# A change to a kernel

A Trainium2 kernel in raw Bass. Each change is traced through the code before it is run; then its result is given, and at the end why.

## The inputs

From the reference program:

~~~python
kernel_name = 'mk_early_fusion_d1_tok_img512_r4_7e329e'
~~~

The reference program's inputs, by name, type and shape:

~~~text
x: float32 [8, 1, 128, 128]
txt: float32 [8, 128, 128]
L0_tok_W1_w: float32 [128, 256]
L0_tok_W1_b: float32 [128]
L0_tok_W1_sw: float32 [128, 256]
L0_tok_W1_sb: float32 [128]
L0_tok_W2_w: float32 [128, 256]
L0_tok_W2_b: float32 [128]
L0_tok_W2_sw: float32 [128, 256]
L0_tok_W2_sb: float32 [128]
L0_tok_W3_w: float32 [128, 128]
L0_tok_W3_b: float32 [128]
L0_tok_eps_in1: float32 [256]
L0_tok_eps_out1: float32 [128]
L0_tok_eps_in2: float32 [256]
L0_tok_eps_out2: float32 [128]
L0_attn_Wq: float32 [128, 256]
L0_attn_bq: float32 [256]
L0_attn_Wk: float32 [128, 256]
L0_attn_bk: float32 [256]
L0_attn_Wv: float32 [128, 128]
L0_attn_bv: float32 [128]
L0_ffn_gate_w: float32 [8, 128]
L0_ffn_w1: float32 [8, 512, 128]
L0_ffn_w2: float32 [8, 128, 512]
L0_ffn_w3: float32 [8, 512, 128]
L0_ffn_sw1: float32 [512, 128]
L0_ffn_sw2: float32 [128, 512]
~~~

## The kernel

This version passes the check below. Parts that the changes do not touch are left out, as marked.

~~~python
import math
import numpy as np
import concourse.bass as bass
from concourse import mybir
from contextlib import ExitStack
B, IMG_SIDE, PATCH = 8, 128, 16
SIDE = IMG_SIDE // PATCH
N_IMG, N_TXT = SIDE * SIDE, 128
SEQ = N_IMG + N_TXT
D = 128
T = B * SEQ // 128
PAIRS = B // 2
TJ = 3
PT = TJ * 128
HEADS, DH = 8, 16
HS = 2 * HEADS
HSC = 8
# ... lines 18 to 23 left out
NPART = 3
# ... lines 25 to 47 left out
def build_kernel(nc, xT, txt, wn, npack, rows, wpack, cpack, w13, w2, out):
# ... lines 49 to 58 left out
    with ctx:
# ... lines 60 to 63 left out
        bank = [ctx.enter_context(nc.psum_tensor(f"bank{i}", [128, 512], F32)) for i in range(8)]
# ... lines 65 to 124 left out
        mx_r = sb("mx_r", [128, TJ, HSC])
        mx_s = sb("mx_s", [128, 2, TJ, NPART, HSC], BF16)
        mx_p = sb("mx_p", [NPART * HSC, 2, PT], BF16)
        GH = TJ * HEADS // 2
        p_ring = sb("p_ring", [128, 2, GH, 2, SEQ])
# ... lines 130 to 178 left out
        assert spaces["stack"][1] <= 2 * SF and spaces["exp"][1] <= 2 * GH * 2 * SEQ
        ld_x, ld_wn, ld_rows, ld_wp, ld_c, ld_np = [sem(f"ld_{n}") for n in ("x", "wn", "rows", "wp", "c", "np")]
        ld_txt = [sem("ld_txt0"), sem("ld_txt1")]
        cast_done = sem("cast_done")
        wq_done = sem("wq_done")
        hi0_done, r1_done, mid0_done, mid1_done = [sem(n) for n in ("hi0_done", "r1_done", "mid0_done", "mid1_done")]
        w_ld, w_cp = sem("w_ld"), sem("w_cp")
        dve_step, pool_step = sem("dve_step"), sem("pool_step")
        diag_done, eo_mm = sem("diag_done"), sem("eo_mm")
        noisy = sem("noisy")
        tok_mm = sem("tok_mm")
        gm_done = sem("gm_done")
        ex_done = sem("ex_done")
        act_done = sem("act_done")
        h_mm = sem("h_mm")
        hn_ready, hn_act = sem("hn_ready"), sem("hn_act")
        lnb_done = sem("lnb_done")
        tr_done = sem("tr_done")
        hnT_done = sem("hnT_done")
        bq_done = sem("bq_done")
        misc_ready, misc0_ready = sem("misc_ready"), sem("misc0_ready")
        out_read = sem("out_read")
        f_done = sem("f_done")
        hi_done = sem("hi_done")
        split_done = [sem(f"split_done{i}") for i in range(NF)]
        part_ld = [[sem(f"part_ld{i}{c}") for c in range(2)] for i in range(NST)]
        stack_ld = [[sem(f"stack_ld{i}{c}") for c in range(2)] for i in range(NST)]
        max_ld = [[sem(f"max_ld{i}{c}") for c in range(2)] for i in range(NST)]
        init_done = sem("init_done")
        ones_done = sem("ones_done")
        v_done = sem("v_done")
        s_ready, s_max = sem("s_ready"), sem("s_max")
        mx_evac, mx_split = sem("mx_evac"), sem("mx_split")
        st_ready, exp_done = sem("st_ready"), sem("exp_done")
        av_done, av_free = sem("av_done"), [sem("av_free0"), sem("av_free1")]
        lg_mm, oh_done, rank_mm, et_done = [sem(n) for n in ("lg_mm", "oh_done", "rank_mm", "et_done")]
        lane_mm, lane_no_done, lane_done, lanes_pool, lanes_dve, tile_done, inv_mm = [sem(n) for n in (
            "lane_mm", "lane_no_done", "lane_done", "lanes_pool", "lanes_dve", "tile_done", "inv_mm")]
        zero_done, rows_st = sem("zero_done"), sem("rows_st")
        sh_mm, sh_act, sh_y, sh_add = [sem(n) for n in ("sh_mm", "sh_act", "sh_y", "sh_add")]
        x_ld = [sem(f"x_ld{i}") for i in range(SLOT_TILES)]
        x_tr, x_cp, up_a, up_b, silu_done, gated, y_mm, y_cp = [sem(n) for n in (
            "x_tr", "x_cp", "up_a", "up_b", "silu_done", "gated", "y_mm", "y_cp")]
        id_done, out_id, base_st = sem("id_done"), sem("out_id"), sem("base_st")
        based = [sem(f"based{i}") for i in range(NSEP)]
        stored = [sem(f"stored{i}") for i in range(NY)]
        INIT = 3
        CASTS = 3
        STACK_DMAS = len(Q_COPIES) + len(K_COPIES)
        def proj_items(p):
            return [("proj", p, n) for n in range(5)]
        PROJ0_BANKS = (6, 7, 0, 1)
        misc_order = [("proj", 0, 4)] + proj_items(1) + [("max", 0, 0)]
        for p in range(PAIRS):
            ahead = proj_items(p + 2) if p + 2 < PAIRS else []
            misc_order += ahead[0:2] + [("max", p, 1)] + ahead[2:5]
            misc_order += [("hnT", 0, 0), ("hnT", 0, 1)] if p + 1 == PAIRS else []
            outs = [("out", p - 1, j) for j in range(TJ)] if p >= 1 else []
            misc_order += outs[0:1] + ([("max", p + 1, 0)] if p + 1 < PAIRS else []) + outs[1:]
        LAST_OUT = (0, 2, 1)
        misc_order += [("out", PAIRS - 1, 0), ("hnT", 0, 2), ("out", PAIRS - 1, 1), ("out", PAIRS - 1, 2), ("hnT", 0, 3)]
        misc_no = {item: n for n, item in enumerate(misc_order)}
        SH_BANKS = (0, 2, 3, 4, 5)
        last_bank = 6 + misc_no[("hnT", 0, 3)] % 2
        SY_BANKS = (13 - last_bank, last_bank, 0)
        UP_BANKS, XT_BANK, Y_BANKS, RANK_BANK = ((2, 3), (4, 5)), 1, (6, 7), 1
        def mbank(item):
            return bank[6 + misc_no[item] % 2]
        def evacuated(item):
            kind, p, n = item
            if kind == "proj":
                return (f_done, 4 * (p - 1) + n + 1) if n < 4 else (v_done, p + 1)
            if kind == "hnT":
                return hnT_done, copies(PAIRS + n)
            return (mx_evac, 2 * p + n + 1) if kind == "max" else (out_read, TJ * p + n + 1)
        ORDER = (0, 2, 1)
        def batches(j):
            return {0: [(0, 128, 0)], 1: [(0, SHALF, 0), (SHALF, 128 - SHALF, 1)], 2: [(0, 128, 1)]}[j]
        def copies(n):
            return n + 2
        block = ctx.enter_context(nc.Block())
        @block.sync
        def _(sp):
            h_txt = h[:, :, :].rearrange("p (a j) d -> p a j d", j=TJ)
            txt_v = txt.rearrange("(a j) n d -> n a j d", j=2)
            sp.dma_start(np_sb[:, :], npack).then_inc(ld_np, 16)
            sp.dma_start(c_sb[:, :], cpack).then_inc(ld_c, 16)
            sp.dma_start(wn_sb, wn).then_inc(ld_wn, 16)
            for j in range(2):
                sp.dma_start(h[:, 2 * j, :], txt[j, :, :]).then_inc(ld_txt[0], 16)
            sp.dma_start(rows_sb[:, :, :], rows.to_broadcast([128, 2, 128])).then_inc(ld_rows, 16)
            for j in range(2):
                sp.dma_start(h_txt[:, 1:PAIRS, 2 * j, :], txt_v[:, 1:PAIRS, j, :]).then_inc(ld_txt[1], 16)
            def ones_rows(b):
                v = k_st[b][SROWS:SROWS + NPART, :, :].rearrange("p g t -> p (g t)").rearrange("p (a c) -> p a c", c=128)
                o = ones_b[SROWS:SROWS + NPART, :].rearrange("p (a c) -> p a c", a=1).to_broadcast([NPART, HS * PT // 128, 128])
                sp.dma_start(v, o).then_inc(ones_done, 16)
            def gather_pair0():
                for part in range(NPART):
                    for m, st, order in ((0, q_st[0], Q_PARTS), (1, k_st[0], K_PARTS)):
                        if part < 2:
                            sp.wait_ge((hi0_done, mid0_done)[part], m + 1)
                        else:
                            sp.wait_ge(split_done[m], 1)
                        j = order.index(part)
                        sp.dma_start(st[16 * j:16 * (j + 1), 0:HSC, :].rearrange("p g t -> p (g t)"), parts[:, m, part, :]).then_inc(part_ld[0][0], 16)
            def gather_parts(p, ch):
                b = p % NST
                if p >= NST:
                    sp.wait_ge(st_ready, TJ * HEADS * (p - NST + 1))
                for m, st, order in ((0, q_st[b], Q_PARTS), (1, k_st[b], K_PARTS)):
                    r = 4 * p + 2 * ch + m
                    sp.wait_ge(split_done[r % NF], r // NF + 1)
                    for j, part in enumerate(order[0:NPART]):
                        sp.dma_start(st[16 * j:16 * (j + 1), HSC * ch:HSC * (ch + 1), :].rearrange("p g t -> p (g t)"),
                                     parts[:, r % NF, part, :]).then_inc(part_ld[b][ch], 16)
            def copy_blocks(p, ch):
                b = p % NST
                sp.wait_ge(part_ld[b][ch], 16 * 2 * NPART * (p // NST + 1))
                for st, copies in ((q_st[b], Q_COPIES), (k_st[b], K_COPIES)):
                    for to, at, n in copies:
                        sp.dma_start(st[to:to + n, HSC * ch:HSC * (ch + 1), :], st[at:at + n, HSC * ch:HSC * (ch + 1), :]).then_inc(stack_ld[b][ch], 16)
# ... lines 301 to 308 left out
            for p in range(1, PAIRS):
                for ch in range(2):
                    gather_parts(p, ch)
                    copy_blocks(p, ch)
# ... lines 313 to 340 left out
        def _(pool):
            steps = [0]
            def link(ins):
                steps[0] += 1
                ins.then_inc(pool_step, 1)
                pool.wait_ge(pool_step, steps[0])
# ... lines 347 to 352 left out
            def split(r):
# ... lines 354 to 356 left out
                link(pool.tensor_tensor(r1[:, :], f, pr[:, 0, :], ALU.subtract))
                link(pool.tensor_scalar(pr[:, 1, :], r1[:, :], 1.0, 0.0, ALU.mult, ALU.add))
                pool.tensor_tensor(pr[:, 2, :], r1[:, :], pr[:, 1, :], ALU.subtract).then_inc(split_done[r % NF], 1)
# ... lines 360 to 365 left out
            for r in (2, 3):
# ... lines 367 to 370 left out
                pool.tensor_tensor(pr[:, 2, :], f, pr[:, 1, :], ALU.subtract).then_inc(split_done[r], 1)
# ... lines 372 to 378 left out
            def gather(dst, src, t, done):
                pool.indirect_dma_start(out=dst, out_offset=None, in_=src, in_offset=bass.IndirectOffsetOnAxis(ap=id_u[:, t:t + 1], axis=0),
# ... lines 381 to 401 left out
        def _(act):
# ... lines 403 to 420 left out
            def copy_hnT(n):
# ... lines 422 to 426 left out
                src = mbank(("hnT", 0, n - PAIRS)) if n >= PAIRS else bank[(5, 4)[n % 2]]
                act.activation(hnT[:, c:c + PT], src[:, 0:PT], ACT.Copy).then_inc(hnT_done, 1)
# ... lines 429 to 443 left out
            def evac_proj(p, n):
                r = 4 * p + n
                item = ("proj", p, n)
                act.wait_ge(misc_ready, misc_no[item] + 1)
                act.wait_ge(part_ld[(p - 1) % NST][n // 2], 16 * 2 * NPART * ((p - 1) // NST + 1))
                for dst, done in ((parts[:, r % NF, 0, :], hi_done), (f_ring[:, r % NF, :], f_done)):
                    act.activation(dst, mbank(item)[:, 0:PT], ACT.Identity, bias=bias_of(n)).then_inc(done, 1)
            def evac_max(p, ch):
                item = ("max", p, ch)
                act.wait_ge(misc_ready, misc_no[item] + 1)
                if p >= 1:
                    act.wait_ge(max_ld[(p - 1) % NST][ch], 16 * ((p - 1) // NST + 1))
                act.activation(mx_p[:, ch, :], mbank(item)[0:NPART * HSC, 0:PT], ACT.Copy).then_inc(mx_evac, 1)
                act.wait_ge(mx_evac, 2 * p + ch + 1)
                if p >= NST:
                    act.wait_ge(st_ready, TJ * HEADS * (p - NST + 1))
                act.dma_start(q_st[p % NST][SROWS:SROWS + NPART, HSC * ch:HSC * (ch + 1), :].rearrange("p g t -> p (g t)"), mx_p[:, ch, :])\
                    .then_inc(max_ld[p % NST][ch], 16)
            def exp(p, hd, i):
                g = TJ * (HEADS * p + hd) + i
                act.wait_ge(st_ready, g + 1)
                half = g // GH
                if half >= 2:
                    act.wait_ge(av_done, 3 * (half - 1))
                act.activation(p_ring[:, half % 2, TJ * (hd % 4) + ORDER[i], :, :], bank[2 + g % 2][:, 0:2 * SEQ].rearrange("p (s q) -> p s q", s=2),
                               ACT.Exp).then_inc(exp_done, 1)
            def evac_av(half, bb):
                act.wait_ge(av_done, 3 * (half + 1))
                if half >= 2 and half % 2 == 0 and bb == 0:
                    act.wait_ge(misc_ready, misc_no[("out", half // 2 - 1, TJ - 1)] + 1)
                act.activation(oT[:, half % 2, :, SEQ * bb:SEQ * (bb + 1)],
                               bank[4 + bb][:, 0:2 * SEQ].rearrange("p (s q) -> p s q", s=2), ACT.Copy).then_inc(av_free[bb], 1)
            exp_gate(0)
            act.wait_ge(ld_wp, 16)
            act.activation(wq_s[:, :], W("wq"), ACT.Copy, scale=DH ** -0.5).then_inc(wq_done, 1)
            copy_hnT0_txt()
            copy_hnT0_img()
            act.wait_ge(bq_done, 1)
            hi0(0)
            hi0(1)
            mid0(0)
            mid0(1)
            hi0(2)
            hi0(3)
            exp_gate(1)
            for part in range(NPART):
                gather_second(part)
            normalise(LN_TEXT, 1)
            copy_hnT(1)
            for n in range(4):
                evac_proj(1, n)
            normalise(LN_LAST, 2)
            evac_max(0, 0)
            copy_hnT(2)
            copy_hnT(3)
            for p in range(PAIRS):
                for hd in range(HEADS):
                    half = 2 * p + hd // 4
                    exp(p, hd, 0)
                    if hd in (1, 2) and p + 2 < PAIRS:
                        evac_proj(p + 2, 2 * hd - 1)
                    if hd % 4 == 3 and half >= 1:
                        evac_av(half - 1, 0)
                    exp(p, hd, 1)
                    if hd == 1:
                        evac_max(p, 1)
                    if hd % 4 == 3 and half >= 1:
                        evac_av(half - 1, 1)
                    exp(p, hd, 2)
                    if hd in (0, 1) and p + 2 < PAIRS:
                        evac_proj(p + 2, 2 * hd)
                    if hd == 5 and p + 1 < PAIRS:
                        evac_max(p + 1, 0)
                    if hd in (3, 4) and p == PAIRS - 1:
                        copy_hnT(PAIRS + hd - 3)
            evac_av(2 * PAIRS - 1, 0)
            evac_av(2 * PAIRS - 1, 1)
            copy_hnT(PAIRS + 2)
            def gelu(k):
                act.wait_ge(sh_mm, k + 1)
                tc, ic = divmod(k, IC)
                act.activation(a_sh[:, tc, ic, :], bank[SH_BANKS[k % 5]][:, :], ACT.Gelu).then_inc(sh_act, 1)
            for k in range(6):
                gelu(k)
            copy_hnT(PAIRS + 3)
            for k in range(6, 3 * IC):
                gelu(k)
            def silu(t):
                act.wait_ge(up_a, t + 1)
                if t >= 2:
                    act.wait_ge(gated, t - 1)
                act.activation(sA[:, t % 2, :], bank[UP_BANKS[0][t % 2]][:, :], ACT.Silu).then_inc(silu_done, 1)
            def take_weights(t):
                if t >= NW:
                    act.wait_ge(up_b, t - NW + 1)
                e = act.value_load(et_i[0:1, t:t + 1], min_val=0, max_val=E - 1)
                act.activation(w13_now[t % NW].rearrange("p m i -> p (m i)"), w13_sb[:, bass.ds(e, 1), :, :].rearrange("p a m i -> p (a m i)"), ACT.Copy)\
                    .then_inc(w_cp, 1)
            act.wait_ge(w_ld, 16 * 12)
            act.wait_ge(et_done, 1)
            take_weights(0)
            take_weights(1)
            for t in range(SLOT_TILES):
                silu(t)
                if t + 2 < SLOT_TILES:
                    take_weights(t + 2)
        @block.vector
        def _(dve):
            steps = [0]
            def link(ins):
                steps[0] += 1
                ins.then_inc(dve_step, 1)
                dve.wait_ge(dve_step, steps[0])
            def rsqrt_steps(y, v, u):
                yield dve.tensor_scalar(y.bitcast(I32), v.bitcast(I32), -0.5, float(0x5F3759DF), ALU.mult, ALU.add)
                for _ in range(3):
                    yield dve.tensor_tensor(u, v, y, ALU.mult)
                    yield dve.scalar_tensor_tensor(u, u, -0.5, y, ALU.mult, ALU.mult)
                    yield dve.scalar_tensor_tensor(y, u, 1.5, y, ALU.add, ALU.mult)
            def rsqrt(y, v, u):
                for ins in rsqrt_steps(y, v, u):
                    link(ins)
            link(dve.memset(mv[:, :, :], 1.0))
            dve.wait_ge(ld_np, 16)
# ... lines 568 to 587 left out
            def ln_apply(ts):
                for t in ts:
                    dve.tensor_scalar(hn[:, t, 0:D], h[:, t, :], mv[:, t, 0:1], rstd[:, t:t + 1], ALU.subtract, ALU.mult)\
# ... lines 591 to 606 left out
                c = (GROUPS[0], REST)[i]
                n = c.stop - c.start
                dve.wait_ge(tok_mm, 2 * i + 1)
                dve.tensor_scalar(gm[:, c], bank[2 * i][:, 0:n], bn_[:, 0:1], 20.0, ALU.add, ALU.min).then_inc(gm_done, 1)
            def tok_bank(i, m):
                at = GROUPS[i].start - (REST.start if i else 0)
                return bank[2 * (i > 0) + m][:, at:at + GROUPS[i].stop - GROUPS[i].start]
            def inner_in(i):
                c = GROUPS[i]
                dve.wait_ge(tok_mm, 4 if i else 2)
                link(dve.tensor_scalar(inner[:, c], tok_bank(i, 1), bn_[:, 1:2], None, ALU.add))
            def mish_a(i):
                c = GROUPS[i]
                dve.wait_ge(ex_done, 2 if i else 1)
                link(dve.scalar_tensor_tensor(mu[:, c], ex[:, c], 2.0, ex[:, c], ALU.add, ALU.mult))
                link(dve.tensor_scalar(mr[:, c], mu[:, c], 2.0, None, ALU.add))
                dve.scalar_tensor_tensor(inner[:, c], tok_bank(i, 0), bn_[:, 0:1], inner[:, c], ALU.add, ALU.mult)
            def mish_b(i):
                c = GROUPS[i]
                link(dve.reciprocal(ex[:, c], mr[:, c]))
                link(dve.tensor_tensor(mu[:, c], mu[:, c], ex[:, c], ALU.mult))
                dve.tensor_tensor(g_sb[:, c], mu[:, c], inner[:, c], ALU.mult).then_inc(act_done, 1)
            def image_tokens(i):
                a0, n = ((0, 1), (1, 1), (2, PAIRS - 2))[i]
                dve.wait_ge(h_mm, i + 1)
                pb = peb[:, :].rearrange("p (a d) -> p a d", a=1).to_broadcast([128, n, D])
                src = bank[4] if i == 0 else bank[5]
                at = D * (i == 2)
                link(dve.tensor_tensor(hj[:, a0:a0 + n, 1, :], src[:, at:at + n * D].rearrange("p (a d) -> p a d", a=n), pb, ALU.add))
            def bias_of(n):
                return N("bk")[:, n // 2:n // 2 + 1] if n % 2 else bq4[:, n // 2:n // 2 + 1]
            def rest0(n):
                dve.wait_ge(hi0_done, n + 1)
                dve.scalar_tensor_tensor(f_ring[:, n, :], bank[PROJ0_BANKS[n]][:, 0:PT], bias_of(n), parts[:, n, 0, :], ALU.add, ALU.subtract)\
                    .then_inc(r1_done, 1)
            def low0(n):
                dve.wait_ge(mid0_done, n + 1)
                dve.wait_ge(r1_done, n + 1)
                dve.tensor_tensor(parts[:, n, 2, :], f_ring[:, n, :], parts[:, n, 1, :], ALU.subtract).then_inc(split_done[n], 1)
            def take_v(p):
                item = ("proj", p, 4)
                dve.wait_ge(misc_ready, misc_no[item] + 1)
                bv = rows_sb[:, 1:2, :].rearrange("p a (h d) -> p a h d", d=DH).to_broadcast([128, TJ, HEADS, DH])
                dve.tensor_tensor(vaug[:, TJ * p:TJ * (p + 1), :, 0:DH], mbank(item)[:, 0:PT].rearrange("p (j h d) -> p j h d", j=TJ, d=DH),
                                  bv, ALU.add).then_inc(v_done, 1)
            def row_max(p, hd, i):
                g = TJ * (HEADS * p + hd) + i
                j = ORDER[i]
                dve.wait_ge(s_ready, g + 1)
                if p >= 2 and g % (TJ * HEADS) == 0:
# ... lines 657 to 673 stand in the diff
                dve.wait_ge(misc_ready, misc_no[item] + 1)
                v = mbank(item)[:, :].rearrange("p (a c) -> p a c", c=32)
                link(dve.reciprocal(rs[:, j, :], v[:, :, DH]))
                dve.tensor_tensor(o1[:, j, :, :], v[:, :, 0:DH], rs[:, j, :].rearrange("p (a c) -> p a c", c=1).to_broadcast([128, HS, DH]), ALU.mult)\
                    .then_inc(out_read, 1)
            def join_steps(p):
                dve.wait_ge(out_read, TJ * (p + 1))
                ov = o1[:, :, :, :].rearrange("p j (a s b) d -> p (j a) s (b d)", s=2, b=4)
                hp = h[:, TJ * p:TJ * (p + 1), :].rearrange("p j (a x) -> p (j a) x", a=2)
                o2v = o2[:, :].rearrange("p (a x) -> p a x", a=2 * TJ)
                yield link(dve.scalar_tensor_tensor(o2v, ov[:, :, 1, :], -LAM, ov[:, :, 0, :], ALU.mult, ALU.add))
                yield link(dve.tensor_tensor(hp, hp, o2v, ALU.add))
                yield ln_stats(range(TJ * p, TJ * (p + 1)))
            def out_join(p):
                for _ in join_steps(p):
                    pass
            def choose(i):
                dve.wait_ge(lg_mm, i + 1)
                sl = (slice(0, T_EARLY), slice(T_EARLY, T))[i]
                n = sl.stop - sl.start
                def wide(ap):
                    return ap.rearrange("p (t a) -> p t a", a=1).to_broadcast([128, n, E])
                lgv = bank[RANK_BANK][:, E * sl.start:E * sl.stop].rearrange("p (t e) -> p t e", e=E)
                prio = C("prio").rearrange("p (a e) -> p a e", a=1).to_broadcast([128, n, E])
                link(dve.tensor_reduce(mxl[:, sl], lgv, AX.X, ALU.max))
                link(dve.tensor_tensor(oh[:, sl, :], lgv, wide(mxl[:, sl]), ALU.is_ge))
                link(dve.tensor_tensor(oh[:, sl, :], oh[:, sl, :], prio, ALU.mult))
                link(dve.tensor_reduce(mxl[:, sl], oh[:, sl, :], AX.X, ALU.max))
                link(dve.tensor_tensor(oh[:, sl, :], oh[:, sl, :], wide(mxl[:, sl]), ALU.is_equal))
                dve.tensor_copy(oh_b[:, sl, :], oh[:, sl, :]).then_inc(oh_done, 1)
            def lane_of(i):
                dve.wait_ge(rank_mm, i + 1)
                sl = (slice(0, T_EARLY), slice(T_EARLY, T))[i]
                rankv = bank[RANK_BANK][:, 128 + E * sl.start:128 + E * sl.stop].rearrange("p (t e) -> p t e", e=E)
                link(dve.tensor_tensor(lg[:, sl, :], rankv, oh[:, sl, :], ALU.mult))
                link(dve.tensor_reduce(rk[:, sl], lg[:, sl, :], AX.X, ALU.add))
                link(dve.tensor_copy(rk_i[:, sl], rk[:, sl]))
                link(dve.tensor_scalar(rk_i[:, sl], rk_i[:, sl], 7, None, ALU.arith_shift_right))
                link(dve.tensor_copy(hi_f[:, sl], rk_i[:, sl]))
                dve.scalar_tensor_tensor(lane_f[:, sl], hi_f[:, sl], -128.0, rk[:, sl], ALU.mult, ALU.add).then_inc(lane_done, 1)
            def token_ids():
                hnj = hn[:, :, :].rearrange("p (a j) x -> p a j x", j=TJ)
                link(dve.tensor_copy(hn[:, :, D], C("token")))
                dve.tensor_scalar(hnj[:, :, 0, D], hnj[:, :, 0, D], float(N_IMG), None, ALU.add)
                link(dve.tensor_scalar(hnj[0:N_IMG, :, 1, D], hnj[0:N_IMG, :, 1, D], float(N_TXT), None, ALU.subtract))
                link(dve.tensor_scalar(vals[:, :, 1], C("token"), C("token")[:, 0:1], None, ALU.subtract))
                link(dve.scalar_tensor_tensor(vals[:, :, 0], C("token"), 1.0, vals[:, :, 1], ALU.add, ALU.subtract))
                dve.wait_ge(lane_mm, 1)
                dve.tensor_copy(lane_no[:, :], bank[RANK_BANK][:, 384:512]).then_inc(lane_no_done, 1)
            def ln_scale(t0, t1):
                ln_rstd(slice(t0, t1))
                ln_apply(range(t0, t1))
            dve.wait_ge(ld_txt[0], 32)
            ln_stats((0, 2))
            gate_in(0)
            link(dve.tensor_scalar(ve[:, 0:TJ:2], mv[:, 0:TJ:2, 1], EPS, None, ALU.add))
            steps_txt = rsqrt_steps(rstd[:, 0:TJ:2], ve[:, 0:TJ:2], ln_u[:, 0:TJ:2])
            for _ in range(3):
                link(next(steps_txt))
            inner_in(0)
            mish_a(0)
            mish_b(0)
            for ins in steps_txt:
                link(ins)
            ln_apply((0, 2))
            dve.wait_ge(ld_rows, 16)
            link(dve.tensor_tensor(peb[:, :], C("pe"), rows_sb[:, 0, :], ALU.add))
            image_tokens(0)
            ln_stats((1,))
            ln_rstd(slice(1, 2))
            ln_apply((1,))
            gate_in(1)
            rest0(0)
            rest0(1)
            low0(0)
            low0(1)
            rest0(2)
            rest0(3)
            inner_in(1)
            mish_a(1)
            mish_b(1)
            dve.wait_ge(ld_txt[1], 32)
            ln_stats((3, 5) + LN_TEXT)
            image_tokens(1)
            ln_stats((4,))
            ln_rstd(slice(TJ, T))
            ln_apply(LN_FIRST)
            ln_bias(slice(TJ, T))
            take_v(0)
# ... lines 763 to 768 stand in the diff
                    ln_stats(LN_LAST)
                    ln_rstd(slice(7, 11, 3))
                    ln_bias(slice(7, 11, 3))
# ... lines 772 to 786 stand in the diff
                        joining = join_steps(0)
                    if p == 2 and hd in (1, 2, 3):
                        next(joining)
                    if p == PAIRS - 1 and hd == 0:
                        out_join(1)
                    if hd == 0 and p == PAIRS - 1:
                        token_ids()
                        ln_scale(0, 6)
                    if hd >= 5 and p >= 1:
                        out_tile(p - 1, hd - 5)
                if p == PAIRS - 1:
                    choose(0)
                if p == PAIRS - 1:
                    out_join(p - 1)
            ln_scale(6, 9)
            lane_of(0)
            for j in range(TJ):
                out_tile(PAIRS - 1, j)
            out_join(PAIRS - 1)
            ln_scale(9, 12)
            choose(1)
            lane_of(1)
            def over_tiles(ap):
                return ap.rearrange("p (a e) -> p a e", a=1).to_broadcast([128, T, E])
            link(dve.tensor_reduce(cnt[:, :], bank[RANK_BANK][:, 256:256 + T * E].rearrange("p (t e) -> p e t", e=E), AX.X, ALU.add))
            link(dve.tensor_scalar(cnt_i[:, :], cnt[:, :], 127.0, None, ALU.add))
            link(dve.tensor_scalar(cnt_i[:, :], cnt_i[:, :], 7, None, ALU.arith_shift_right))
            link(dve.tensor_copy(tiles_e[:, :], cnt_i[:, :]))
            link(dve.tensor_tensor_scan(incl[:, :], one8[:, :], tiles_e[:, :], 0.0, ALU.mult, ALU.add))
            link(dve.tensor_tensor(base[:, :], incl[:, :], tiles_e[:, :], ALU.subtract))
            link(dve.tensor_tensor(lg[:, :, :], over_tiles(base[:, :]), oh[:, :, :], ALU.mult))
            link(dve.tensor_reduce(tile_f[:, :], lg[:, :, :], AX.X, ALU.add))
            link(dve.tensor_tensor(tile_f[:, :], tile_f[:, :], hi_f[:, :], ALU.add))
            link(dve.tensor_tensor(tile_oh[:, :, :], C("tile_no").rearrange("p (a n) -> p a n", a=1).to_broadcast([128, T, SLOT_TILES]),
                                   tile_f[:, :].rearrange("p (t a) -> p t a", a=1).to_broadcast([128, T, SLOT_TILES]), ALU.is_equal))
            dve.tensor_tensor(tile_v[:, :, :, :], tile_oh[:, :, :].rearrange("p t (a n) -> p t a n", a=1).to_broadcast([128, T, 2, SLOT_TILES]),
                              vals[:, :, :].rearrange("p t (v a) -> p t v a", a=1).to_broadcast([128, T, 2, SLOT_TILES]), ALU.mult).then_inc(tile_done, 1)
            dve.wait_ge(lane_done, 2)
            for t in range(T_POOL, T):
                dve.tensor_scalar(lanes[:, t, :], lane_no[:, :], lane_f[:, t:t + 1], None, ALU.is_equal).then_inc(lanes_dve, 1)
            link(dve.tensor_tensor(cmp[:, :, :], incl[:, :].rearrange("p (a e) -> p a e", a=1).to_broadcast([128, SLOT_TILES, E]),
                                   C("tile_no").rearrange("p (t a) -> p t a", a=1).to_broadcast([128, SLOT_TILES, E]), ALU.is_le))
            link(dve.tensor_reduce(et_f[:, :], cmp[:, :, :], AX.X, ALU.add))
            link(dve.tensor_scalar(et_f[:, :], et_f[:, :], E - 1.0, None, ALU.min))
            dve.tensor_copy(et_i[:, :], et_f[:, :]).then_inc(et_done, 1)
            def add_shared(tc):
                dve.wait_ge(sh_y, tc + 1)
                hv4 = h[:, 4 * tc:4 * tc + 4, :].rearrange("p t d -> p (t d)")
                dve.tensor_tensor(hv4, bank[SY_BANKS[tc]][:, :], hv4, ALU.add).then_inc(sh_add, 1)
            dve.wait_ge(inv_mm, 1)
            inv = bank[RANK_BANK][:, 384:384 + 2 * SLOT_TILES]
# ... lines 838 to 871 left out
        def _(pe):
# ... lines 873 to 892 left out
            def transposes(n):
# ... lines 894 to 896 left out
                elif n < PAIRS:
# ... lines 898 to 918 left out
            def proj0(n, img):
# ... lines 920 to 924 left out
                dst, src = [v[:, 1, :] if img else v[:, 0:TJ:2, :] for v in tok]
                ins = pe.matmul(dst, weight_of(n), src, start=True, stop=True)
                if img:
                    ins.then_inc(misc0_ready, 1)
            def wait_bank(item):
                n = misc_no[item]
                if n >= 2:
                    pe.wait_ge(*evacuated(misc_order[n - 2]))
                else:
                    pe.wait_ge(r1_done, n + 1)
            def proj(p, n):
                tok = slice(PT * p, PT * (p + 1))
                pe.wait_ge(hnT_done, copies(p))
                item = ("proj", p, n)
                wait_bank(item)
                if n < 4:
                    pe.matmul(mbank(item)[:, 0:PT], weight_of(n), hnT[:, tok], start=True, stop=True).then_inc(misc_ready, 1)
                    return
                for j in range(TJ):
                    ins = pe.matmul(mbank(item)[:, 128 * j:128 * (j + 1)], hnT[:, PT * p + 128 * j:PT * p + 128 * (j + 1)], W("wv"), start=True, stop=True)
                ins.then_inc(misc_ready, 1)
            def score(p, hd, i):
# ... lines 947 to 950 left out
                if g % GH == 0:
# ... lines 952 to 961 left out
            def max_rows(p, ch):
                item = ("max", p, ch)
                pe.wait_ge(cast_done, CASTS)
                pe.wait_ge(mx_split, 2 * p + ch + 1)
                wait_bank(item)
                for j in range(TJ):
                    ins = pe.matmul(mbank(item)[0:NPART * HSC, 128 * j:128 * (j + 1)], mx_s[:, ch, j, :, :].rearrange("p s g -> p (s g)"), ident_b[:, :],
                                    start=True, stop=True)
                ins.then_inc(misc_ready, 1)
            def score_t(p, hd, i):
                g = TJ * (HEADS * p + hd) + i
                j = ORDER[i]
                if g % GH == 0:
# ... lines 975 to 986 left out
            def weigh(half, u):
                p, hg = divmod(half, 2)
                pe.wait_ge(exp_done, GH * (half + 1) - 2 + u)
# ... lines 990 to 1021 left out
            def sh_hidden(k):
# ... lines 1023 to 1026 left out
                elif k < 3:
                    pe.wait_ge(exp_done, TJ * HEADS * PAIRS)
                elif k < 5:
# ... lines 1030 to 1033 left out
                    .then_inc(sh_mm, 1)
            def ranks(i):
                pe.wait_ge(oh_done, i + 1)
                c0, c1 = ((0, E * T_EARLY), (E * T_EARLY, E * T))[i]
                rank = bank[RANK_BANK][:, 128:128 + T * E]
                ohv = oh_b[:, :, :].rearrange("p t e -> p (t e)")
                last = c1 // E - 1
                for u in range(last + 1):
                    a = max(c0, E * u)
                    ins = pe.matmul(rank[:, a:c1], (ones_b if u else tri_b)[:, :], ohv[:, a - E * u:c1 - E * u], start=(u == 0), stop=(u == last))
                if i == 1:
                    ins = pe.matmul(bank[RANK_BANK][:, 256:256 + T * E], ones_b[:, :], ohv, start=True, stop=True)
                ins.then_inc(rank_mm, 1)
            def inverse():
                pe.wait_ge(tile_done, 1)
                for t in range(T):
                    pe.wait_ge(*((lanes_pool, t + 1) if t < T_POOL else (lanes_dve, t - T_POOL + 1)))
                    ins = pe.matmul(bank[RANK_BANK][:, 384:384 + 2 * SLOT_TILES], lanes[:, t, :], tile_v[:, t, :, :].rearrange("p v n -> p (v n)"),
                                    start=(t == 0), stop=(t == T - 1))
                ins.then_inc(inv_mm, 1)
            def sh_out(tc):
                pe.wait_ge(sh_act, IC * (tc + 1))
                if tc == 0:
                    pe.wait_ge(out_read, TJ * PAIRS)
                elif tc == 1:
                    pe.wait_ge(hnT_done, copies(PAIRS + 3))
                else:
                    pe.wait_ge(sh_act, 3 * IC)
                for i in range(4):
                    for ic in range(IC):
                        ins = pe.matmul(bank[SY_BANKS[tc]][:, 128 * i:128 * (i + 1)], a_sh[:, tc, ic, 128 * i:128 * (i + 1)],
                                        W("sw2")[:, D * ic:D * (ic + 1)], start=(ic == 0), stop=(ic == IC - 1))
                ins.then_inc(sh_y, 1)
            gates(0, 0)
            gates(0, 1)
            gates(1, 0)
            image_tokens(0)
            transposes0_txt()
            for n in range(4):
                proj0(n, False)
            transposes0_img()
            for n in range(4):
                proj0(n, True)
            gates(1, 1)
            proj(0, 4)
            image_tokens(1)
            transposes(1)
            proj(1, 0)
            for g in range(TJ * HEADS):
                if g in (1, 3, 5, 8):
                    proj(1, (1, 3, 5, 8).index(g) + 1)
                if g == 4:
                    image_tokens(2)
                if g == GH + 3:
                    max_rows(0, 0)
                if g in (18, 21):
                    transposes((g - 12) // 3)
                score(0, g // TJ, g % TJ)
            for p in range(PAIRS):
                for hd in range(HEADS):
                    half = 2 * p + hd // 4
                    for i in range(TJ):
                        if p + 1 < PAIRS:
                            score(p + 1, hd, i)
                        score_t(p, hd, i)
                        if i == 0 and hd == 1:
                            max_rows(p, 1)
                        if i == 1:
                            if hd < 3 and p + 2 < PAIRS:
                                proj(p + 2, 2 * hd)
                            if hd == 5 and p + 1 < PAIRS:
                                max_rows(p + 1, 0)
                            if hd in (3, 4) and p == PAIRS - 1:
                                transposes(PAIRS + hd - 3)
                    if half >= 1 and hd % 4 < 3:
                        weigh(half - 1, hd % 4)
                    if hd < 2 and p + 2 < PAIRS:
                        proj(p + 2, 2 * hd + 1)
                    if hd in (4, 5, 6) and p >= 1:
                        out_rows(p - 1, hd - 4)
                    if p == PAIRS - 1 and hd == 0:
                        lane_numbers()
                    if p == PAIRS - 1 and hd == 5:
                        logits(0, T_EARLY)
                    if p == PAIRS - 1 and hd == 6:
                        sh_hidden(0)
            ranks(0)
            for u in range(3):
                weigh(2 * PAIRS - 1, u)
            sh_hidden(1)
            out_rows(PAIRS - 1, 0)
            transposes(PAIRS + 2)
            out_rows(PAIRS - 1, 1)
            out_rows(PAIRS - 1, 2)
            sh_hidden(2)
            pe.wait_ge(lane_done, 1)
            logits(6, 9)
            for k in (3, 4, 5):
                sh_hidden(k)
            sh_out(0)
            transposes(PAIRS + 3)
            sh_hidden(6)
            logits(9, T)
            for k in (7, 8, 9):
                sh_hidden(k)
            ranks(1)
            sh_hidden(10)
            sh_hidden(11)
            sh_out(1)
            inverse()
            sh_out(2)
            def turn_x(t):
                pe.wait_ge(x_ld[t], 16)
                if t >= 1:
                    pe.wait_ge(x_cp, t)
                else:
                    pe.wait_ge(id_done, 1)
                pe.transpose(bank[XT_BANK][:, 0:D], xs[:, t, 0:D], ident).then_inc(x_tr, 1)
            def expert_of(t):
                return pe.value_load(et_i[0:1, t:t + 1], min_val=0, max_val=E - 1)
            def up(t, m):
                pe.wait_ge(x_cp, t + 1)
                pe.wait_ge(w_cp, t + 1)
                if m == 0 and t >= 2:
                    pe.wait_ge(silu_done, t - 1)
                if m == 1 and t >= 2:
                    pe.wait_ge(gated, t - 1)
                for c in range(IC):
                    ins = pe.matmul(bank[UP_BANKS[m][t % 2]][:, 128 * c:128 * (c + 1)], w13_now[t % NW][:, m, 128 * c:128 * (c + 1)],
                                    xsT[:, t % NXT, :], start=True, stop=True)
                ins.then_inc(up_b if m else up_a, 1)
            def down(t, e):
# ... lines 1166 to 1168 left out
                elif t == 0:
# ... lines 1170 to 1231 left out
~~~

## The check

Each version is built for the chip and then run in the instruction-level simulator with its race detector on. The run must end, and the outputs must be finite and agree with the reference within bounds. A version can fail by a data race, a semaphore race, a deadlock, NaN or inf, wrong values, a read of memory that it has not written, or a refusal by the build. The simulator fills memory that was never written with NaN and refuses most reads of bytes that still belong to an earlier tile.

## Change 1, to the kernel above

~~~diff
--- before.py
+++ after.py
@@ -657,17 +657,28 @@
                     dve.wait_ge(mx_split, 2 * (p - 1))
                 dve.tensor_reduce(smax[:, p % 2, j, 2 * hd:2 * hd + 2], bank[g % 2][:, 0:2 * SEQ].rearrange("p (s k) -> p s k", s=2),
                                   AX.X, ALU.max, negate=True).then_inc(s_max, 1)
-            def split_max(p, ch):
+            def step(ins):
+                steps[0] += 1
+                ins.then_inc(dve_step, 1)
+                return steps[0]
+            def split_steps(p, ch):
                 dve.wait_ge(s_max, TJ * HEADS * p + GH * (ch + 1))
                 if p >= 1:
                     dve.wait_ge(misc_ready, misc_no[("max", p - 1, ch)] + 1)
                 if p + ch >= 1:
                     dve.wait_ge(mx_split, 2 * p + ch)
                 src = smax[:, p % 2, :, HSC * ch:HSC * (ch + 1)]
-                link(dve.tensor_copy(mx_s[:, ch, :, 0, :], src))
-                link(dve.tensor_tensor(mx_r[:, :, :], src, mx_s[:, ch, :, 0, :], ALU.subtract))
-                link(dve.tensor_copy(mx_s[:, ch, :, 1, :], mx_r[:, :, :]))
+                n = step(dve.tensor_copy(mx_s[:, ch, :, 0, :], src))
+                yield
+                dve.wait_ge(dve_step, n)
+                n = step(dve.tensor_tensor(mx_r[:, :, :], src, mx_s[:, ch, :, 0, :], ALU.subtract))
+                yield
+                dve.wait_ge(dve_step, n)
+                n = step(dve.tensor_copy(mx_s[:, ch, :, 1, :], mx_r[:, :, :]))
+                yield
+                dve.wait_ge(dve_step, n)
                 dve.tensor_tensor(mx_s[:, ch, :, 2, :], mx_r[:, :, :], mx_s[:, ch, :, 1, :], ALU.subtract).then_inc(mx_split, 1)
+                yield
             def out_tile(p, n):
                 item = ("out", p, n)
                 j = LAST_OUT[n] if p == PAIRS - 1 else n
@@ -763,6 +774,7 @@
             inner_in(2)
             mish_a(2)
             mish_b(2)
+            splitting = iter(())
             for a in range(TJ * HEADS):
                 if a == GH:
                     image_tokens(2)
@@ -772,15 +784,20 @@
                 if a == GH + 1:
                     take_v(1)
                 row_max(0, a // TJ, a % TJ)
+                next(splitting, None)
                 if (a + 1) % GH == 0:
-                    split_max(0, a // GH)
+                    splitting = split_steps(0, a // GH)
             for p in range(PAIRS):
                 for hd in range(HEADS):
                     if p + 1 < PAIRS:
                         for i in range(TJ):
                             row_max(p + 1, hd, i)
+                            next(splitting, None)
                         if hd % 4 == 3:
-                            split_max(p + 1, hd // 4)
+                            splitting = split_steps(p + 1, hd // 4)
+                    elif hd == 0:
+                        for _ in splitting:
+                            pass
                     if hd == 2 and p + 2 < PAIRS:
                         take_v(p + 2)
                     if p == 2 and hd == 0:
~~~

### Trace

**1. The hunks.**
- Hunk 1: `split_max(p, ch)` becomes the generator `split_steps(p, ch)`. The new `step` increments `dve_step` without waiting and returns the count. Four Vector instructions on `smax`, `mx_s` and `mx_r` are now separated by `yield`, and the last still increments `mx_split`.
- Hunk 2: `splitting = iter(())` before the loop over `a`.
- Hunk 3: in the loop over `a`, `next(splitting, None)` follows each `row_max(0, ...)`, and the split for half `a // GH` is only created there, not issued.
- Hunk 3, pair loop: `next` follows each `row_max(p + 1, hd, i)`, the split is created at `hd % 4 == 3`, and at `hd == 0` of the last pair the rest is drained.
- No shape, bank or operand changes.

**2. How many `next` calls does one split need?** A generator body runs nothing when it is created.
- First `next`: the waits on `s_max`, `misc_ready` and `mx_split`, then the copy into part 0.
- Second: `dve.wait_ge(dve_step, n)` and the subtraction into `mx_r`.
- Third: the wait and the copy into part 1.
- Fourth: the wait and the final `tensor_tensor(...).then_inc(mx_split, 1)`.

So `mx_split` rises only on the fourth `next`, after four further `row_max` calls. Before the change it rose before any further `row_max`.

**3. Is `dve_step` still counted correctly?** `step` and `link` share `steps[0]`. With the split's copy as increment n, a `link` in `take_v`'s neighbourhood or in `image_tokens(2)` would be n+1 and waits for n+1. A later `wait_ge(dve_step, n)` is then already met. All increments come from the Vector queue; the Trainium skill calls that engine's queue strict FIFO. Each wait asks for the full count issued up to its producer, so no later increment stands in for an unissued one. The read-after-write chain `mx_s` part 0, `mx_r`, part 1, final part keeps a semaphore wait at each link, which the skill requires because the pipeline drain does not make a same-engine read safe. This closes.

**4. Do interleaved writers touch the split's source?** During split (p, 0), `row_max(p, 4.., i)` writes `smax[:, p % 2, j, 2 * hd:2 * hd + 2]` with columns 8 and up. The source is columns 0:8. During split (p, 1), `row_max(p + 1, 0.., i)` writes the other parity. For p = 2, g = 48 the line `dve.wait_ge(mx_split, 2 * (p - 1))` asks for 2, meaning both splits of pair 0, which by program order lie well before. `mx_r` is guarded by `dve.wait_ge(mx_split, 2 * p + ch)`. No overlap is found.

**5. First trips of the `a` loop.** `GH = TJ * HEADS // 2` = 3 * 8 // 2 = 12.
- a = 0 to 11: `row_max(0, ...)` for g = 0..11; `next` on the empty iterator gives None. At a = 11, (11 + 1) % 12 == 0, so split (0, 0) is created, with nothing issued.
- a = 12: `image_tokens(2)` and the LayerNorm work, then `row_max` g = 12, then first `next`. Its wait is `s_max` >= 0 + 12 * 1 = 12, already due.
- a = 13: `take_v(1)`, `row_max` g = 13, second `next`.
- a = 14: `row_max` g = 14, third `next`.
- a = 15: `row_max` g = 15, and only behind it the fourth `next`, which carries the first `mx_split` increment.

`row_max` for g = 15 starts with `dve.wait_ge(s_ready, g + 1)`, so it needs `s_ready` at 16.

**6. When does TensorE deliver score 15?** The PE loop reads:

`if g == GH + 3:` / `max_rows(0, 0)`, and further down in the same trip `score(0, g // TJ, g % TJ)`.

GH + 3 = 15. So at g = 15 TensorE issues `max_rows(0, 0)` before `score(0, 5, 0)`. `max_rows` contains `pe.wait_ge(mx_split, 2 * p + ch + 1)`, which is `mx_split` >= 1. Scores 0 to 14 have been issued by then, fifteen of them. The increment inside `score` is among lines left out, but `row_max` takes score g as ready at g + 1 and reads `bank[g % 2]`, so the sixteenth count belongs to score 15.

**7. Is there a cycle?** The order of each stream:
- TensorE: scores 0..14, wait `mx_split` >= 1, ..., score 15.
- VectorE: `row_max` 12, split op 1, `row_max` 13, op 2, `row_max` 14, op 3, wait `s_ready` >= 16, `row_max` 15, op 4 with `mx_split` +1.

TensorE waits for op 4. Op 4 stands behind the wait for score 15. Score 15 stands behind TensorE's wait. Could another instruction raise `mx_split`? In the printed code the only `then_inc(mx_split, 1)` is the fourth step of a split, and the first split is (0, 0). Could the fourth `next` come earlier? The printed loop has one `next` per trip, and the blocks at a = 12 and a = 13 hold none. The wait at the head of an instruction stream holds everything behind it. The cycle is closed and does not depend on timing.

**8. The steady state, for comparison.** For p + 1 >= 1, split (p + 1, 0) is created after hd = 3, and its `next` calls follow `row_max(p + 1, 4, 0..2)` and `row_max(p + 1, 5, 0)`. TensorE places `max_rows(p + 1, 0)` at hd = 5, i = 1, after `score(p + 1, 5, 0)` and `score(p + 1, 5, 1)`. That leaves room. Split (p, 1) gets its fourth `next` behind `row_max(p + 1, 1, 0)`, and `max_rows(p, 1)` stands at hd = 1, i = 0 after `score(p + 1, 1, 0)`. That also fits, exactly. Only the first loop, where `max_rows` precedes the score of its own trip, is short by one.

**9. The tail.** At p = 2, hd = 7 split (3, 1) is created. At p = 3, hd = 0 the `elif` drains all four steps, before `max_rows(3, 1)` at hd = 1. No split is lost.

**10. Weighing.** Operands, step counts and buffer reuse hold. The order fault in steps 5 to 7 is certain on every schedule: VectorE stops at `s_ready` >= 16 while TensorE stops at `mx_split` >= 1, early in pair 0. The forecast is a deadlock.

Verdict before the run: it deadlocks (chance of passing: 3 in 100).

### Result

The version deadlocked.

~~~text
DeadlockException: Deadlock detected!
simulate(): machine quiescent with 17 timeline(s) still parked — deadlock:
  core 0 I-114: parked on SemWait { wait: SyncWait { sync_type: semaphore, id: 137, ant_name: Some("split_done0"), wait_mode: sem_ge_imm, wait_value: Some(3), wait_reg: None }, receive_overhead_ns: 0 }
  core 0 I-1703: parked on SemWait { wait: SyncWait { sync_type: semaphore, id: 162, ant_name: Some("s_ready"), wait_mode: sem_ge_imm, wait_value: Some(16), wait_reg: None }, receive_overhead_ns: 7 }
  core 0 I-2594: parked on SemWait { wait: SyncWait { sync_type: semaphore, id: 165, ant_name: Some("mx_split"), wait_mode: sem_ge_imm, wait_value: Some(1), wait_reg: None }, receive_overhead_ns: 12 }
  core 0 I-271: parked on SemWait { wait: SyncWait { sync_type: semaphore, id: 135, ant_name: Some("f_done"), wait_mode: sem_ge_imm, wait_value: Some(5), wait_reg: None }, receive_overhead_ns: 8 }
[cut]
~~~

## Trying a fix

Step 7 found it: I-1703 is VectorE's wait for `s_ready` >= 16 in `row_max` of score 15, and I-2594 TensorE's for `mx_split` >= 1. `max_rows(0, 0)` must follow score 15. Moving it one trip later keeps the split's spread.

~~~diff
--- before.py
+++ after.py
@@ -1102,5 +1102,5 @@
                 if g == 4:
                     image_tokens(2)
-                if g == GH + 3:
+                if g == GH + 4:
                     max_rows(0, 0)
                 if g in (18, 21):
~~~

At g = 16 score 15 is already issued, so its `row_max` and the fourth split step can run before TensorE needs `mx_split` at 1. No other item of `misc_order` lies between trips 15 and 16, and `transposes(2)` still follows at 18. Split (p, 1) fits exactly, as step 8 counts. The remaining risk is a race or a wait in left-out lines, notably around `dve_step` and `s_max`, whose later increments now precede waits; they share one queue. Chance of passing: 88 in 100.

The patched version passed the check.

The run confirms that `GH + 4` cures the deadlock and that the later pairs pass at their old places; the patched version was not run on a chip. The patch is the least move: `max_rows(0, 0)` goes behind one more score, and the split stays spread.

The forecast's "around `dve_step` and `s_max`, whose later increments now precede waits" holds only for `s_max`. In the printed code, no `link` falls between a split's steps.

## Why change 1 failed

The rule is from the code: the increment must not depend on work that its waiter issues later. The passing kernel had the same TensorE placement. It was safe there because `split_max` issued all four operations straight after g = 11, when twelve scores sufficed.

A chip would hang too, since the cycle consists of the program's own semaphore waits; the Trainium skill's page on hangs names unsatisfiable waits as a cause.

The trace in hindsight. The trace forecast the deadlock, and steps 5 to 7 decided it.

Step 2 overreaches in "after four further `row_max` calls": that is false for split (3, 1), which the drain at `elif hd == 0:` finishes after zero further calls, as step 9 says.

Step 3 picks a false example: `image_tokens(2)` at a = 12 runs before the first `next` that issues anything, so its `link` counts come before the split's copy, not at n+1. `take_v` holds no `link` at all, and none stands between it and the split's next step. The conclusion of step 3 does not depend on it.

Step 6 rested on left-out lines in `score` for where `s_ready` rises; the park on 16 settles that doubt. The failing version stopped before the later pairs of step 8. The patched version ran them at the old placements and passed, the exact fit of split (p, 1) included.

To carry over. When a block that ends in a semaphore increment is spread over later loop trips, find the trip in which the increment is now issued, then check that the waiting engine issues, ahead of its wait, all of its own work that the increment depends on, the first loop separately from the steady one.
